# A change to a kernel

A Trainium2 kernel in raw Bass. Each change is traced through the code before it is run; then its result is given, and at the end why.

## The inputs

The reference program's inputs, by name, type and shape:

~~~text
x: float32 [4, 128, 128]
ctx_1024: float32 [4, 2048, 128]
mask_BxS2_bk0: bool [4, 2048]
L0_xattn_g1: float32 [128]
L0_xattn_b1: float32 [128]
L0_xattn_g2: float32 [128]
L0_xattn_b2: float32 [128]
L0_xattn_Wq: float32 [128, 1024]
L0_xattn_Wkv: float32 [128, 2048]
L0_xattn_Wout: float32 [1024, 128]
L0_attn_w_qkv: float32 [384, 128]
L0_attn_w_proj: float32 [128, 128]
L0_attn_b_proj: float32 [128]
L0_ffn_router_w: float32 [128, 8]
L0_ffn_expert_bias: float32 [8]
L0_ffn_w1: float32 [8, 128, 128]
L0_ffn_w2: float32 [8, 128, 128]
L0_ffn_w3: float32 [8, 128, 128]
L0_ffn_sw1: float32 [128, 128]
L0_ffn_sw2: float32 [128, 128]
L0_ffn_sw3: float32 [128, 128]
L1_attn_Wq: float32 [128, 128]
L1_attn_bq: float32 [128]
L1_attn_Wk: float32 [128, 128]
L1_attn_bk: float32 [128]
L1_attn_Wv: float32 [128, 128]
L1_attn_bv: float32 [128]
L1_attn_Wo: float32 [128, 128]
L1_attn_bo: float32 [128]
L1_attn_rel_bias: float32 [32, 16]
L1_attn_W1: float32 [128, 128]
L1_attn_b1: float32 [128]
L1_attn_W2: float32 [128, 128]
L1_attn_b2: float32 [128]
L1_ffn_shared_w1: float32 [256, 128]
L1_ffn_shared_w2: float32 [128, 256]
L1_ffn_expert_w1: float32 [8, 256, 128]
L1_ffn_expert_w2: float32 [8, 128, 256]
L1_ffn_router_w: float32 [8, 128]
L1_ffn_ln_gamma: float32 [128]
L1_ffn_ln_beta: float32 [128]
~~~

## The kernel

This version passes the check below. Parts that the changes do not touch are left out, as marked.

~~~python
from contextlib import ExitStack
import numpy as np
import concourse.bass as bass
from concourse import mybir
F32 = mybir.dt.float32
F32R = mybir.dt.float32r
BF16 = mybir.dt.bfloat16
U8 = mybir.dt.uint8
U32 = mybir.dt.uint32
ALU = mybir.AluOpType
ACT = mybir.ActivationFunctionType
AX = mybir.AxisListType
P = 128
B = 4
CTX = 2048
CT = CTX // P
KT = CT + 1
H, DH = 16, 64
NQ = 4
QH = H // NQ
QC = QH * P
PASSES = B * NQ
TILES = PASSES * KT
E = 8
FE = 2 * (E + 1)
HA = 16
# ... lines 27 to 29 left out
SETUP_SLOTS = ([[("wv", 0), ("wv", 1)], [("wv", 2), ("wv", 3)]]
               + [[("wvo", i), ("wvo", i + 1)] for i in range(0, 8, 2)]
               + [[("wT", 0), ("wT", 1)], [("rel", 0), ("wT", 2)], []] + [[("bias", i)] for i in range(4)]
               + [[], [], [], [("scale", 0)], [("scale", 1)]] + [[("tern", i)] for i in range(27)]
               + [[("w1T", i), ("w2T", i)] for i in range(5)] + [[("store", 0)]])
TAIL_SLOTS = [
    [("ln", 0)], [("a_norm", 0)], [("a_hT", 0)], [("a_qkv", 0)], [("a_mask", 0)], [],
# ... lines 37 to 45 left out
    [("e_norm", 0)], [("e_hT", 0)], [("e_qkv", 0)], [("e_turn", 0)], [("e_keys", 0)], [("e_v", 0)],
# ... lines 47 to 52 left out
SETUP_STEPS = sum(SETUP_SLOTS, [])
TAIL_STEPS = sum(TAIL_SLOTS, [])
QUIET = {"rel", "scale", "tern", "store", "ln", "a_norm", "a_mask", "a_ln", "a_soft", "a_square", "f_norm", "f_silu", "f_pick", "f_gate",
         "x_norm", "x_exp", "e_norm", "e_turn", "e_keys", "e_att", "e_back", "g_norm", "g_silu", "g_pick", "g_out"}
EARLY_FILLS = [("wk", i) for i in range(4)] + [("wq", i) for i in range(2)]
SETUP_FILLS = EARLY_FILLS + [s for s in SETUP_STEPS if s[0] not in QUIET]
TAIL_FILLS = [s for s in TAIL_STEPS if s[0] not in QUIET]
def setup_fill(name, i):
# ... lines 61 to 70 stand in the diff
    if k:
        slots[1], slots[2] = [("y", k - 1, 0)], [("y", k - 1, 1)]
# ... lines 73 to 99 stand in the diff
    LOW_COUNTS[_n] = sum(low_engine(_m) == low_engine(_n) for _m in range(1, _n + 1))
assert FIRST_TAIL_SLOT + len(TAIL_SLOTS) <= NQ * KT and len(SETUP_SLOTS) <= NQ * KT
LN_A, LN_F, LN_C, LN_E, LN_Z, LN_Z2, LN_G = range(7)
LNS = 7
def build(nc, A, out):
    with ExitStack() as ctx:
# ... lines 106 to 115 left out
        con = sb("con", [P, 2 * P + HA + 4 + E])
# ... lines 117 to 129 left out
        half = sb("half", [P, KT])
# ... lines 131 to 135 left out
        rw0 = sb("rw0", [P, E])
        ebias = sb("ebias", [P, E])
# ... lines 138 to 143 left out
        tern_dram = nc.dram_tensor("ternary_weights", (2, P, FE * P), F32, kind="Internal").ap()
        xf = sb("xf", [P, KT, P])
        xh = sb("xh", [P, KT, P], F32R)
        xl = sb("xl", [P, KT, P], F32R)
        xTh = sb("xTh", [P, 2, KT * P], F32R)
        xTl = sb("xTl", [P, 2, KT * P], F32R)
        latT = sb("latT", [P, P])
        masku = sb("masku", [P, CT], U8)
        maskb = sb("maskb", [P, 2, KT])
        maskbb = sb("maskbb", [P, CT], BF16)
        maskrow = sb("maskrow", [P, CTX], BF16)
        stats = sb("stats", [P, KT, 6])
        mv = sb("mv", [P, KT, 2])
        veps = sb("veps", [P, KT])
        rstd = sb("rstd", [P, KT])
# ... lines 159 to 161 left out
        Qh = sb("Qh", [P, 2, QH, 2, P], F32R)
        Ql = sb("Ql", [P, 2, QH, 2, P], F32R)
        mxs = sb("mxs", [P, QH, 5])
        nm = sb("nm", [P, QH])
        crow = sb("crow", [QH, 2, 2, P])
        low_sum = sb("low_sum", [QH, 2, P])
        lrow = sb("lrow", [QH, 2, 2, P], F32R)
# ... lines 169 to 175 left out
        arena = sb("arena", [P, 3 * FE * P])
        ar = [arena[:, FE * P * i:FE * P * (i + 1)] for i in range(3)]
# ... lines 178 to 188 left out
        sc8 = sb("sc8", [P, 6, E])
        idx = sb("idx", [P, E], U32)
        idf = sb("idf", [P, E])
# ... lines 192 to 199 left out
        tern = [sb("tern1", [P, 3, FE]), sb("tern2", [P, 3, E + 1])]
        fwa = ar[2].rearrange("p (w e n) -> p w e n", w=2, e=E + 1)
        fwb = ar[1][:, (E + 1) * P:].rearrange("p (e n) -> p e n", e=E + 1)
# ... lines 203 to 226 left out
        mx_full = sem("mx_full")
# ... lines 228 to 230 left out
        k_xf = sem("keys_normalised")
        k_one = sem("keys_ones_set")
        k_split = sem("keys_split")
        k_h = sem("high_part_done")
# ... lines 235 to 251 left out
        t_silu = sem("tail_silu_done")
        u_ready = sem("swiglu_products_ready")
# ... lines 254 to 260 left out
        def tile(k, i):
            return KT * k + i + 1
        def place(n):
            return (n - 1) // KT, (n - 1) % KT
# ... lines 265 to 268 left out
        def mx_done(ins, step):
            return ins.then_inc(mx_free[MX_NUMBER[step] % 2], 1)
        def mx_wait_done(eng, step):
            n = MX_NUMBER[step]
            eng.wait_ge(mx_free[n % 2], n // 2 + 1)
        def tl_done(ins, fill):
            return ins.then_inc(tl_free[fill % 2], 1)
# ... lines 276 to 279 left out
        def low(eng, n):
            eng.wait_ge(s_ph, n)
            if n > 3:
                eng.wait_ge(s_pv, n - 3)
            eng.tensor_tensor(probl[:, n % 3, :], prob[:, n % 3, :], probh[:, n % 3, :].bitcast(F32),
                              ALU.subtract).then_inc(s_pl[low_engine(n)], 1)
        def low_wait_done(eng, n):
            eng.wait_ge(s_pl[low_engine(n)], LOW_COUNTS[n])
# ... lines 288 to 292 left out
        def tail_copy_out(eng, tl, name, i):
            copy = eng.copy if on_act(name, i) else eng.tensor_copy
            if name == "f_h":
                m = min(2, E + 1 - 2 * i)
                pre = ar[0].rearrange("p (w e t) -> p w e t", w=2, e=E + 1)
                return copy(pre[:, :, 2 * i:2 * i + m, :], tl[:, :].rearrange("p (w e t) -> p w e t", w=2, e=2)[:, :, 0:m, :])
            m = P * min(4, FE - 4 * i) if name == "g_h" else 512
            place = {"x_c": 1, "x_p": 1, "e_p": 2, "g_h": 0}[name]
            return copy(ar[place][:, 512 * i:512 * i + m], tl[:, 0:m])
        def high_count(step):
            return 1 + [s for s in MX_ORDER if s[0] in ("key", "Q")].index(step)
        block = ctx.enter_context(nc.Block())
# ... lines 305 to 311 stand in the diff
            if b >= 3:
                sp.wait_ge(d_out, 16 * (b - 2))
            sp.dma_start(xs[:, b % 3, :], A["x"][b]).then_inc(d_x, 16)
        @block.sync
        def _(sp):
# ... lines 317 to 323 left out
            for i, n in enumerate(("L0_attn_w_proj", "L1_attn_Wq", "L1_attn_Wk", "L1_attn_Wv", "L1_attn_Wo",
                                   "L1_attn_W1", "L1_attn_W2")):
                sp.dma_start(wn[:, 3 + i, :], A[n]).then_inc(d_wn, 16)
            sp.dma_start(wn[0:E, 10, :], A["L1_ffn_router_w"]).then_inc(d_wn, 16)
# ... lines 328 to 331 left out
            for dst, n in ((ebias[:, :], "L0_ffn_expert_bias"), (bproj[:, :], "L0_attn_b_proj"), (bqkv[:, 0, :], "L1_attn_bq"),
                           (bqkv[:, 1, :], "L1_attn_bk"), (bqkv[:, 2, :], "L1_attn_bv"), (b_o[:, :], "L1_attn_bo"),
                           (b_2[:, :], "L1_attn_b2")):
                sp.dma_start(dst, A[n].partition_broadcast(P)).then_inc(d_brd, 16)
            def mx_step(step):
                name, k, i = step
                q = [a[0:1, k % 2, :, :, :].rearrange("o h v q -> o h (v q)").bitcast(F32) for a in (Qh, Ql)]
                if name == "max" and i == 2:
                    mx_wait_done(sp, ("Q", k, 0))
                    mx_wait_done(sp, ("Q", k, 1))
                    if k:
                        sp.wait_ge(m_rows, k)
                    for part in range(2):
                        sp.dma_start(crow[:, part, :, :].rearrange("h v q -> h (v q)"), q[part]).then_inc(d_crow, 16)
                elif name == "mT":
                    sp.wait_ge(m_rows, k + 1)
                    for part in range(2):
                        sp.dma_start(q[part], lrow[:, part, :, :].rearrange("h v q -> h (v q)").bitcast(F32)).then_inc(d_row, 16)
            def setup(name, i):
                if name == "wT" and i == 0:
                    tl_wait_done(sp, setup_fill("wvo", 7))
                    w1v = w1q.rearrange("p (t d) -> p t d", d=P)
                    sp.dma_start(w1v[:, 0:2 * E, :],
                                 A["L1_ffn_expert_w1"].rearrange("e (c p) d -> p (e c) d", p=P)).then_inc(d_l1, 16)
                    sp.dma_start(w1v[:, 2 * E:FE, :], A["L1_ffn_shared_w1"].rearrange("(c p) d -> p c d", p=P)).then_inc(d_l1, 16)
                    sp.dma_start(w2q[:, 0:2 * E * P].rearrange("p (e f) -> p e f", e=E),
                                 A["L1_ffn_expert_w2"].rearrange("e d f -> d e f")).then_inc(d_l1, 16)
                    sp.dma_start(w2q[:, 2 * E * P:], A["L1_ffn_shared_w2"]).then_inc(d_l1, 16)
                elif name == "store":
                    for j, (w, src) in enumerate((("w1T", w1q), ("w2T", w2q))):
                        tl_wait_done(sp, setup_fill(w, 4))
                        sp.dma_start(tern_dram[j], src).then_inc(d_tern, 16)
            def tail(b, name, i):
                if (name, i) == ("a_s", 3):
                    tail_read(sp, b, "a_s", 3)
                    for w, (n, m) in enumerate((("L0_ffn_w1", "L0_ffn_sw1"), ("L0_ffn_w3", "L0_ffn_sw3"))):
                        sp.dma_start(fwa[:, w, 0:E, :], A[n].rearrange("e d h -> d e h")).then_inc(d_fwa, 16)
                        sp.dma_start(fwa[:, w, E, :], A[m]).then_inc(d_fwa, 16)
                elif name == "a_pv":
                    tail_read(sp, b, "a_pv")
                    sp.dma_start(fwb[:, 0:E, :], A["L0_ffn_w2"].rearrange("e d h -> d e h")).then_inc(d_fwb, 16)
                    sp.dma_start(fwb[:, E, :], A["L0_ffn_sw2"]).then_inc(d_fwb, 16)
                elif (name, i) == ("f_h", 4):
                    tail_read(sp, b, "f_h", 4)
                    sp.dma_start(ar[2][:, 0:CTX].rearrange("p (t d) -> p t d", d=P),
                                 A["ctx_1024"][b].rearrange("(p t) d -> p t d", t=CT)).then_inc(d_raw, 16)
# ... lines 378 to 386 left out
            for step in pass_steps(0):
                mx_step(step)
            for n in range(1, TILES + 1):
                k, i = place(n)
                b, q = divmod(k, NQ)
                if q == 0 and i == 2 and b + 1 < B:
                    load_batch(sp, b + 1)
                for step in mx_slots(k)[i]:
                    mx_step(step)
                for step in beside(SETUP_SLOTS if b == 0 else TAIL_SLOTS, KT * q + i):
# ... lines 397 to 401 left out
        def _(pe):
# ... lines 403 to 408 left out
            def setup(name, i):
# ... lines 410 to 426 left out
                elif name == "wT":
                    if i == 0:
                        pe.wait_ge(d_wn, 16 * 9)
                    for j in range(4 * i, min(4 * i + 4, 11)):
# ... lines 431 to 433 left out
                        else:
                            last = pe.transpose(tl[:, o:o + E], wn[0:E, j, :], ident[0:E, 0:E])
# ... lines 436 to 441 left out
                else:
                    pe.wait_ge(c_tern, 1)
                    w = w1q if name == "w1T" else w2q
                    for j in range(4 * i, min(4 * i + 4, FE)):
                        last = pe.transpose(tl[:, P * (j - 4 * i):P * (j - 4 * i) + P], w[:, P * j:P * j + P], ident)
                last.then_inc(tl_full, 1)
            def mx_step(step):
# ... lines 449 to 459 stand in the diff
                    pe.wait_ge(m_nm, k + 1)
                if n > 1:
                    pe.wait_ge(mx_free[n % 2], n // 2)
                if name == "key":
                    for t in range(4 * i, min(4 * i + 4, KT)):
                        last = pe.transpose(mx[:, P * (t - 4 * i):P * (t - 4 * i) + P], xf[:, t, :], ident)
                elif name == "mask":
# ... lines 467 to 473 left out
                elif name == "Q":
                    for v in range(2):
                        for j in range(2):
                            c, r = 2 * (k % NQ) + j, 64 * i
                            o = 256 * v + P * j
                            last = mm(mx[:, o:o + P], wkT[r:r + 64, c, v, :], qT[r:r + 64, c, :])
                elif name == "max":
                    hh, c = divmod(i, 4)
                    last = mm(mx[:, :], Qh[:, k % 2, hh, 0, :], xTh[:, k // NQ % 2, 512 * c:512 * c + 512])
                elif name == "lat":
                    for hh in range(QH):
                        last = mm(mx[:, P * hh:P * hh + P], Qh[:, k % 2, hh, 1, :], xTh[:, k // NQ % 2, CTX:])
                elif name == "mT":
                    last = pe.transpose(mx[0:QH, 0:P], nm[:, :], ident)
                else:
                    for j in range(2):
                        hh = 2 * i + j
                        o = mx[:, (P + 1) * j:(P + 1) * (j + 1)]
                        mm(o, oc[:, P * hh:P * hh + P], wvo[:, QH * (k % NQ) + hh, 0, :], True, False)
                        last = mm(o, ol[:, P * hh:P * hh + P], wvo[:, QH * (k % NQ) + hh, 1, :], False, True)
                last.then_inc(mx_full, 1)
            def scores(n):
                k, i = place(n)
                if n > 2:
                    pe.wait_ge(s_exp, n - 2)
                if i == 0:
                    pe.wait_ge(d_row, 32 * (k + 1))
                v = 0 if i < CT else 1
                qh, ql = (q[:, k % 2, :, v, :] for q in (Qh, Ql))
                kh, kl = (x[:, k // NQ % 2, P * i:P * i + P] for x in (xTh, xTl))
                o = ps_s[n % 2][:, :]
                mm(o, kh, ql, True, False)
                mm(o, kl, qh, False, False)
                mm(o, kh, qh, False, True).then_inc(s_full, 1)
            def values(n):
                k, i = place(n)
                low_wait_done(pe, n)
                if k % NQ == 0 and i % 4 == 0:
                    pe.wait_ge(k_split, 5 * (k // NQ) + i // 4 + 1)
                if i in (0, CT) and k:
                    pe.wait_ge(s_oc, 2 * k - 1 + (i == CT))
                first, stop = i in (0, CT), i in (CT - 1, CT)
                o = ps_o[i == CT][:, :]
# ... lines 517 to 520 left out
            def tail(b, name, i):
# ... lines 522 to 548 left out
                elif name == "f_log":
                    tail_read(pe, b, "f_hT")
                    last = mm(tl[:, 0:E], hT, rw0[:, :])
                elif name == "f_h":
                    pe.wait_ge(d_fwa, 64 * (b + 1))
                    for e in range(2 * i, min(2 * i + 2, E + 1)):
                        for w in range(2):
# ... lines 556 to 562 stand in the diff
                elif name == "x_hT":
                    pe.wait_ge(h_ready, 6 * b + 3)
                    last = pe.transpose(tl[:, 0:P], h, ident)
                elif name == "x_c":
                    pe.wait_ge(d_raw, 16 * (b + 1))
# ... lines 568 to 580 left out
                elif name == "x_o":
                    tail_read_both(pe, b, "x_p", 3)
                    for t in range(CT):
                        last = mm(tl[:, 0:P], ar[1][:, P * t:P * t + P], ar[2][:, P * t:P * t + P], t == 0, t == CT - 1)
# ... lines 585 to 627 left out
                elif name == "g_log":
                    tail_read(pe, b, "g_hT")
                    last = mm(tl[:, 0:E], hT, wT[:, 10, 0:E])
                elif name == "g_h":
                    pe.wait_ge(d_w1, 16 * (b + 1))
# ... lines 633 to 639 stand in the diff
                            j = 2 * e + c
                            o = P * (e - 3 * i)
                            last = mm(tl[:, o:o + P], ar[0][:, P * j:P * j + P], w2T[:, j, :], c == 0, c == 1)
                last.then_inc(tl_full, 1)
            pe.wait_ge(d_w0, 48)
# ... lines 645 to 658 stand in the diff
                values(n)
                for step in steps[(len(steps) + 1) // 2:]:
                    mx_step(step)
                slot = KT * (k % NQ) + i
                for step in beside(SETUP_SLOTS if k < NQ else TAIL_SLOTS, slot):
                    setup(*step) if k < NQ else tail(k // NQ - 1, *step)
            for i in range(2):
                mx_step(("y", PASSES - 1, i))
# ... lines 667 to 669 left out
        def _(act):
            chain = [0]
            def link(ins):
                chain[0] += 1
                ins.then_inc(a_chain, 1)
                act.wait_ge(a_chain, chain[0])
            def setup(name, i):
# ... lines 677 to 680 left out
                if name in ("wk", "wv"):
                    dst = wkT if name == "wk" else wvT
                    ins = act.copy(dst[:, 2 * i:2 * i + 2, :, :].rearrange("p c v d -> p (c v d)"), tl[:, :])
                elif name == "wq":
                    ins = act.mul(wq2[:, 512 * i:512 * i + 512], tl[:, :], 1.0 / DH ** 0.5)
                elif name == "wvo":
                    v, par, g = i // 4, i // 2 % 2, i % 2
                    h0 = 8 * g + par
                    ins = act.copy(wvo[:, h0:h0 + 7:2, v, 0:P], tl[:, :].rearrange("p (j d) -> p j d", j=4))
                elif name == "wT":
                    if i < 2:
                        ins = act.copy(wT[:, 4 * i:4 * i + 4, :].rearrange("p s c -> p (s c)"), tl[:, :])
                    else:
                        act.copy(wT[:, 8:10, :].rearrange("p s c -> p (s c)"), tl[:, 0:256])
                        ins = act.copy(wT[:, 10, 0:E], tl[:, 256:256 + E])
                elif name == "bias":
                    ins = act.copy(relB[:, :, 32 * i:32 * i + 32], tl[:, :].rearrange("p (k h) -> p h k", h=HA))
                else:
                    m = P * min(4, FE - 4 * i)
                    ins = act.copy((w1q if name == "w1T" else w2q)[:, 512 * i:512 * i + m], tl[:, 0:m])
                tl_done(ins, setup_fill(name, i))
            def mx_step(step):
                name, k, i = step
                mx = mx_of(step)
                if name == "key":
                    c = slice(512 * i, 512 * i + P * min(4, KT - 4 * i))
                    mx_read(act, step)
                    act.copy(xTh[:, k % 2, c], mx[:, 0:c.stop - c.start]).then_inc(k_h, 1)
                elif name == "mask":
                    mx_read(act, step)
                    mx_done(act.copy(maskrow[:, 512 * i:512 * i + 512], mx[:, :]), step)
                elif name == "q":
                    mx_read(act, step)
                    mx_done(act.copy(qT[:, 4 * i:4 * i + 4, :].rearrange("p c q -> p (c q)"), mx[:, :]), step)
                elif name == "Q":
                    mx_read(act, step)
                    act.copy(Qh[:, k % 2, i:i + 3:2, :, :].rearrange("p j v q -> p v j q"), mx[:, :].rearrange("p (v j q) -> p v j q", v=2, j=2)).then_inc(k_h, 1)
            def expo(n):
                k, i = place(n)
                act.wait_ge(s_full, n)
                if n > 3:
                    low_wait_done(act, n - 3)
                act.activation(prob[:, n % 3, :], ps_s[n % 2][:, :], ACT.Exp,
                               bias=maskb[:, k // NQ % 2, i:i + 1]).then_inc(s_exp, 1)
            def high(n):
                act.wait_ge(s_exp, n)
                if n > 3:
                    act.wait_ge(s_pv, n - 3)
                act.copy(probh[:, n % 3, :], prob[:, n % 3, :]).then_inc(s_ph, 1)
            def sums(k, which):
                act.wait_ge(s_pv, tile(k, CT - 1 + which))
                if k:
                    mx_read(act, ("y", k - 1, 1))
                act.copy((oc, ol)[which][:, :], ps_o[which][:, :]).then_inc(s_oc, 1)
            def exp_set():
                act.preload_act_table_set("natural_log_exp_and_others")
            def tail(b, name, i):
# ... lines 738 to 748 left out
                    act.wait_ge(t_soft, 4 * b + i + 1)
                    act.activation(ar[1][:, 512 * i:512 * i + 512], ar[0][:, 512 * i:512 * i + 512],
                                   ACT.Square).then_inc(t_square, 1)
                elif name in ("f_log", "g_log"):
                    tail_read(act, b, name)
# ... lines 754 to 760 stand in the diff
                    for c in (2 * i, 2 * i + 1):
                        a = ar[0][:, 512 * c:512 * c + 512]
                        act.activation(a, a, ACT.Exp, bias=st[:, 0:1], accum_out=st[:, 8 + c:9 + c]).then_inc(t_sexp, 1)
                elif name == "e_s":
                    tl = tlb[tail_fill(b, name, i) % 2]
                    act.wait_ge(e_mx, 4 * b + i + 1)
                    for g in range(4):
                        c = 4 * i + g
                        ins = act.activation(ar[0][:, P * c:P * c + P], tl[:, P * g:P * g + P], ACT.Exp,
                                             bias=s16[:, 0, c:c + 1], accum_out=s16[:, 1, c:c + 1])
# ... lines 771 to 777 stand in the diff
            act.dma_start(wq_sb, A["L0_xattn_Wq"]).then_inc(d_w0, 16)
            act.dma_start(wout_sb, A["L0_xattn_Wout"].rearrange("(c p) n -> p c n", p=P)).then_inc(d_w0, 16)
            act.wait_ge(d_con, 16)
# ... lines 781 to 797 stand in the diff
                    sums(k - 1, 1)
                for step in mx_slots(k)[i]:
                    mx_step(step)
                slot = KT * (k % NQ) + i
                for step in beside(SETUP_SLOTS if k < NQ else TAIL_SLOTS, slot):
                    setup(*step) if k < NQ else tail(k // NQ - 1, *step)
# ... lines 804 to 807 left out
        def _(dve):
            chain = [0]
            def link(ins):
                chain[0] += 1
                ins.then_inc(v_chain, 1)
                dve.wait_ge(v_chain, chain[0])
            def affine_matrices():
# ... lines 815 to 817 left out
                for v in range(2):
                    link(dve.tensor_scalar(tt[:, v, :], ident, cols[:, v:v + 1], None, ALU.mult))
                    link(dve.tensor_copy(tt[:, v, 0:1], cols[:, 2 + v:3 + v]))
                    ins = dve.tensor_scalar(tt[0:1, v, 1:P], ones[0:1, 1:P], cols[0:1, v:v + 1], -1.0, ALU.mult, ALU.mult)
                    if v == 0:
                        link(ins)
                ins.then_inc(c_tt, 1)
            def setup(name, i):
# ... lines 826 to 828 left out
                s3, w, width = ((tern[0], w1q, P), (tern[1], w2q, 2 * P))[i]
                link(dve.tensor_reduce(s3[:, 0, :], w.rearrange("p (t d) -> p t d", d=width), AX.X, ALU.add,
                                       apply_absolute_value=True))
                link(dve.tensor_scalar(s3[:, 0, :], s3[:, 0, :], 1.0 / width, 1e-5, ALU.mult, ALU.max))
                link(dve.reciprocal(s3[:, 1, :], s3[:, 0, :]))
                dve.tensor_scalar(s3[:, 2, :], s3[:, 0, :], -1.0, None, ALU.mult).then_inc(c_scale, 1)
            def key_stats(b, t):
                if t == 0:
                    dve.wait_ge(d_ctx, 32 * (b + 1))
                ins = dve.bn_stats(stats[:, t, :], xf[:, t, :])
                if t == CT - 1:
                    link(ins)
            def key_variance(b):
                for t in range(CT):
                    ins = dve.bn_aggr(mv[:, t, :], stats[:, t, :])
                link(ins)
                dve.tensor_scalar(veps[:, 0:CT], mv[:, 0:CT, 1], EPS, None, ALU.add).then_inc(k_var, 1)
            def key_normalise(b, t):
                if t == 0:
                    dve.wait_ge(k_rstd, 3 * b + 3)
                ins = dve.tensor_scalar(xf[:, t, :], xf[:, t, :], mv[:, t, 0:1], rstd[:, t:t + 1], ALU.subtract, ALU.mult)
                if t == CT - 1:
                    ins.then_inc(k_xf, 1)
            def latent_stats(b, which):
                if which == 0:
                    dve.wait_ge(d_x, 16 * (b + 1))
                link(dve.bn_stats(stats[:, CT, :], (xs[:, b % 3, :], lnx[:, :])[which]))
                link(dve.bn_aggr(mv[:, CT, :], stats[:, CT, :]))
                dve.tensor_scalar(veps[:, CT:KT], mv[:, CT, 1:2], EPS, None, ALU.add).then_inc(k_var, 1)
# ... lines 858 to 867 stand in the diff
                dve.tensor_tensor(xl[:, ts, :], xf[:, ts, :], xh[:, ts, :].bitcast(F32), ALU.subtract).then_inc(k_split, 1)
            def mx_step(step):
                name, k, i = step
                mx = mx_of(step)
                if name == "key":
                    dve.wait_ge(k_h, high_count(step))
                    c = slice(512 * i, 512 * i + P * min(4, KT - 4 * i))
                    if i == 4:
                        dve.tensor_copy(latT[:, :], mx[:, 0:P])
                    mx_done(dve.tensor_tensor(xTl[:, k % 2, c], mx[:, 0:c.stop - c.start], xTh[:, k % 2, c].bitcast(F32),
                                              ALU.subtract), step)
                elif name == "Q":
                    dve.wait_ge(k_h, high_count(step))
                    mx_done(dve.tensor_tensor(Ql[:, k % 2, i:i + 3:2, :, :].rearrange("p j v q -> p v j q"), mx[:, :].rearrange("p (v j q) -> p v j q", v=2, j=2),
                                              Qh[:, k % 2, i:i + 3:2, :, :].rearrange("p j v q -> p v j q").bitcast(F32), ALU.subtract), step)
                elif name == "max":
                    hh, c = divmod(i, 4)
                    mx_read(dve, step)
                    mx_done(dve.tensor_tensor_reduce(junk[:, MX_NUMBER[step] % 2, :], mx[:, :], maskrow[:, 512 * c:512 * c + 512], 1.0, -3.0e38,
                                                     ALU.add, ALU.max, mxs[:, hh, c:c + 1]), step)
                elif name == "lat":
                    mx_read(dve, step)
                    mx_done(dve.tensor_reduce(mxs[:, :, 4], mx[:, :].rearrange("p (h k) -> p h k", h=QH), AX.X, ALU.max), step)
                    mx_wait_done(dve, step)
                    mx_wait_done(dve, ("max", k, 4 * QH - 1))
                    dve.tensor_reduce(nm[:, :], mxs[:, :, :], AX.X, ALU.max, negate=True).then_inc(m_nm, 1)
                elif name == "mT":
                    mx_read(dve, step)
                    dve.wait_ge(d_crow, 32 * (k + 1))
                    link(dve.tensor_tensor(low_sum[:, :, :], crow[:, 0, :, :], crow[:, 1, :, :], ALU.add))
                    mx_done(dve.tensor_tensor(low_sum[:, :, :], low_sum[:, :, :],
                                              mx[0:QH, 0:P].unsqueeze(1).to_broadcast([QH, 2, P]), ALU.add), step)
                    mx_wait_done(dve, step)
                    if k:
                        dve.wait_ge(d_row, 32 * k)
                    link(dve.tensor_copy(lrow[:, 0, :, :], low_sum[:, :, :]))
                    dve.tensor_tensor(lrow[:, 1, :, :], low_sum[:, :, :], lrow[:, 0, :, :].bitcast(F32),
                                      ALU.subtract).then_inc(m_rows, 1)
                elif name == "y":
                    x = xs[:, k // NQ % 3, :]
                    y = mx[:, 0:2 * (P + 1)].rearrange("p (j c) -> p j c", j=2)
                    mx_read(dve, step)
                    link(dve.reciprocal(rl[:, :], y[:, :, P]))
                    link(dve.scalar_tensor_tensor(x, y[:, 0, 0:P], rl[:, 0:1], x, ALU.mult, ALU.add))
                    mx_done(dve.scalar_tensor_tensor(x, y[:, 1, 0:P], rl[:, 1:2], x, ALU.mult, ALU.add), step)
                    mx_wait_done(dve, step)
            def stats_of(b, which, src, eps=EPS):
                link(dve.bn_stats(lst[:, :], src))
                link(dve.bn_aggr(lmv[:, :], lst[:, :]))
                dve.tensor_scalar(lve[:, :], lmv[:, 1:2], eps, None, ALU.add).then_inc(ln_var, 1)
            def norm(b, which, src, dst):
                dve.wait_ge(ln_rstd, LNS * b + which + 1)
                return dve.tensor_scalar(dst, src, lmv[:, 0:1], lrs[:, 0:1], ALU.subtract, ALU.mult)
            def tail(b, name, i):
# ... lines 922 to 928 left out
                def done(ins):
                    tl_done(ins, fill)
# ... lines 931 to 951 left out
                elif name == "a_pv":
# ... lines 953 to 955 left out
                    done(dve.tensor_tensor(o128.rearrange("p (h j) -> p h j", j=8), y[:, :, 0:8],
                                           s16[:, 1, :].unsqueeze(2).to_broadcast([P, HA, 8]), ALU.mult))
# ... lines 958 to 966 left out
                elif name in ("f_log", "g_log"):
                    dve.tensor_reduce(st[:, 0:1], tl[:, 0:E], AX.X, ALU.max, negate=True)
                    done(dve.tensor_copy(sc8[:, 0, :], tl[:, 0:E]))
                elif name in ("f_h", "x_c", "x_p", "e_p", "g_h"):
                    done(tail_copy_out(dve, tl, name, i))
                elif name == "f_pick":
                    dve.wait_ge(t_sexp, 6 * b + 1)
                    link(dve.reciprocal(st[:, 2:3], st[:, 1:2]))
                    link(dve.tensor_scalar(sc8[:, 2, :], sc8[:, 1, :], st[:, 2:3], None, ALU.mult))
                    link(dve.tensor_tensor(sc8[:, 3, :], sc8[:, 2, :], ebias[:, :], ALU.add))
                    link(dve.max(sc8[:, 4, :], sc8[:, 3, :]))
                    link(dve.max_index(idx[:, :], sc8[:, 4, :], sc8[:, 3, :]))
                    link(dve.tensor_copy(idf[:, :], idx[:, :]))
                    link(dve.tensor_scalar(sc8[:, 5, :], iota, idf[:, 0:1], None, ALU.is_equal))
# ... lines 981 to 989 stand in the diff
                        if e < E:
                            ins = dve.scalar_tensor_tensor(x, y, sc8[:, 0, e:e + 1], x, ALU.mult, ALU.add)
                        else:
                            ins = dve.tensor_tensor(x, y, x, ALU.add)
                        if e < 3 * i + 2:
                            link(ins)
                    done(ins)
# ... lines 997 to 1003 left out
                elif name == "x_o":
                    link(dve.tensor_reduce(st[:, 1:2], st[:, 8:12], AX.X, ALU.add))
                    link(dve.reciprocal(st[:, 2:3], st[:, 1:2]))
                    done(dve.scalar_tensor_tensor(x, tl[:, 0:P], st[:, 2:3], x, ALU.mult, ALU.add))
# ... lines 1008 to 1025 left out
                elif name == "e_att":
                    tail_read(dve, b, "e_s", i)
                    link(dve.reciprocal(rc[:, 4 * i:4 * i + 4], s16[:, 1, 4 * i:4 * i + 4]))
                    for c in range(4 * i, 4 * i + 4):
                        n4, g = divmod(c, 4)
                        a = ar[0][:, P * c:P * c + P]
                        ins = dve.scalar_tensor_tensor(a, a, rc[:, c:c + 1], relB[:, 4 * g + n4, :], ALU.mult, ALU.add)
                    ins.then_inc(e_att, 1)
# ... lines 1034 to 1051 left out
                elif name == "g_hT":
                    done(dve.tensor_scalar(hT, tl[:, 0:P], cols[:, 4:5], cols[:, 5:6], ALU.mult, ALU.add))
                elif name == "g_pick":
                    dve.wait_ge(t_sexp, 6 * b + 6)
                    link(dve.reciprocal(st[:, 2:3], st[:, 1:2]))
                    link(dve.tensor_scalar(sc8[:, 2, :], sc8[:, 1, :], st[:, 2:3], None, ALU.mult))
# ... lines 1058 to 1060 left out
                    link(dve.scalar_tensor_tensor(sc8[:, 0, :], iota, idf[:, 0:1], sc8[:, 2, :], ALU.is_equal, ALU.mult))
                elif name == "g_out":
                    dve.sem_inc(x_done, 1)
            affine_matrices()
            for which in range(2):
                latent_stats(0, which)
                latent_normalise(0, which)
# ... lines 1068 to 1085 stand in the diff
                if b + 1 < B:
                    if q == 1 and i < CT:
                        key_stats(b + 1, i)
                    if q == 1 and i == CT:
                        key_variance(b + 1)
                    if q == 2 and i < CT:
# ... lines 1092 to 1100 left out
                slot = KT * q + i
                for step in beside(SETUP_SLOTS if b == 0 else TAIL_SLOTS, slot):
                    setup(*step) if b == 0 else tail(b - 1, *step)
            for i in range(2):
                mx_step(("y", PASSES - 1, i))
# ... lines 1106 to 1108 left out
        def _(pool):
            chain = [0]
            def link(ins):
                chain[0] += 1
                ins.then_inc(g_chain, 1)
                pool.wait_ge(g_chain, chain[0])
            def mask(b):
                pool.wait_ge(d_ctx, 32 * (b + 1))
                if b > 1:
                    pool.wait_ge(s_exp, tile(NQ * (b - 1), -1))
                pool.tensor_scalar(maskb[:, b % 2, 0:CT], masku[:, :], -1.0, NEG, ALU.add, ALU.mult).then_inc(k_mask, 1)
                pool.tensor_scalar(maskbb[:, :], masku[:, :], -1.0, NEG, ALU.add, ALU.mult).then_inc(k_mask, 1)
            def key_power(b, which):
# ... lines 1122 to 1130 stand in the diff
                    left = relb[:, 1, :]
                    link(pool.tensor_copy(relparts[:, 0, :], relb[:, 0, :]))
                    link(pool.tensor_tensor(left, relb[:, 0, :], relparts[:, 0, :], ALU.subtract))
                    link(pool.tensor_copy(relparts[:, 1, :], left))
                    link(pool.tensor_tensor(left, left, relparts[:, 1, :], ALU.subtract))
# ... lines 1136 to 1139 left out
                if name != "tern":
                    return
                pool.wait_ge(c_scale, 2)
                s3, w, width, j = (tern[0], w1q, P, t) if t < FE else (tern[1], w2q, 2 * P, t - FE)
                a = w[:, width * j:width * j + width]
                s, inv, neg = (s3[:, c, j:j + 1] for c in range(3))
                link(pool.tensor_scalar(a, a, inv, MAGIC, ALU.mult, ALU.add))
                link(pool.tensor_scalar(a, a, -MAGIC, s, ALU.add, ALU.mult))
                ins = pool.tensor_scalar(a, a, s, neg, ALU.min, ALU.max)
                link(ins) if t < 26 else ins.then_inc(c_tern, 1)
            def power(b, which):
                pool.wait_ge(ln_var, LNS * b + which + 1)
                pool.tensor_tensor(lrs[:, :], lve[:, :], half[:, 0:1], ALU.pow).then_inc(ln_rstd, 1)
            def tail(b, name, i):
                if name == "ln":
                    power(b, i)
                elif name == "a_mask":
# ... lines 1157 to 1159 left out
                    for c in range(0, HA, 4):
                        pool.tensor_tensor(ar[2][:, P * c:P * c + 512].rearrange("p (h q) -> p h q", h=4),
                                           qk[:, 0:P].unsqueeze(1).to_broadcast([P, 4, P]),
                                           hmask[:, c:c + 4].unsqueeze(2).to_broadcast([P, 4, P]), ALU.mult).then_inc(t_mask, 1)
                elif name == "e_keys":
                    pool.wait_ge(e_kt, b + 1)
                    for n4 in range(4):
                        c = 512 + P * n4
                        pool.tensor_tensor(ar[2][:, 512 * n4:512 * n4 + 512].rearrange("p (g k) -> p g k", g=4),
                                           ar[1][:, c:c + P].unsqueeze(1).to_broadcast([P, 4, P]),
                                           gmask.unsqueeze(2).to_broadcast([P, 4, P]), ALU.mult).then_inc(e_kx, 1)
            pool.memset(zero[:, :], 0.0)
            pool.memset(ones[:, :], 1.0).then_inc(c_pool, 1)
            pool.memset(half[:, :], -0.5)
            for j in range(2):
                pool.memset(maskb[:, j, CT:KT], 0.0)
# ... lines 1176 to 1190 stand in the diff
                        mask(b + 1)
# ... lines 1192 to 1199 stand in the diff
            for step in TAIL_STEPS:
                tail(B - 1, *step)
_INS = ['x', 'ctx_1024', 'mask_BxS2_bk0', 'L0_xattn_g1', 'L0_xattn_b1', 'L0_xattn_g2', 'L0_xattn_b2', 'L0_xattn_Wq',
        'L0_xattn_Wkv', 'L0_xattn_Wout', 'L0_attn_w_qkv', 'L0_attn_w_proj', 'L0_attn_b_proj', 'L0_ffn_router_w',
        'L0_ffn_expert_bias', 'L0_ffn_w1', 'L0_ffn_w2', 'L0_ffn_w3', 'L0_ffn_sw1', 'L0_ffn_sw2', 'L0_ffn_sw3',
# ... lines 1205 to 1208 left out
def constants():
    con = np.zeros((P, 2 * P + HA + 4 + E), np.float32)
# ... lines 1211 to 1215 left out
    con[:, 2 * P + HA + 4:] = np.arange(E)
# ... lines 1217 to 1230 left out
    given.update(con=con, onehot=onehot)
# ... lines 1232 to 1239 left out
~~~

## The check

Each version is built for the chip and then run in the instruction-level simulator with its race detector on. The run must end, and the outputs must be finite and agree with the reference within bounds. A version can fail by a data race, a semaphore race, a deadlock, NaN or inf, wrong values, a read of memory that it has not written, or a refusal by the build. The simulator fills memory that was never written with NaN and refuses most reads of bytes that still belong to an earlier tile.

## Change 1, to the kernel above

~~~diff
--- before.py
+++ after.py
@@ -61,10 +61,12 @@
     return SETUP_FILLS.index((name, i)) + 1
 def tail_fill(b, name, i=0):
     return len(SETUP_FILLS) + b * len(TAIL_FILLS) + TAIL_FILLS.index((name, i)) + 1
-def key_steps(b):
-    return [("key", b, i) for i in range(5)] + [("mask", b, i) for i in range(4)] + [("q", b, i) for i in range(2)]
+def latent_steps(b):
+    return [("mask", b, i) for i in range(4)] + [("key", b, CT // 4)] + [("q", b, i) for i in range(2)]
 def pass_steps(k):
-    return ([("Q", k, i) for i in range(2)] + [("max", k, i) for i in range(4 * QH)] + [("lat", k, 0), ("mT", k, 0)])
+    keys = [("key", k // NQ, i) for i in range(CT // 4)] if k % NQ == 0 else []
+    return ([("Q", k, i) for i in range(2)] + keys + [("max", k, i) for i in range(4 * QH)]
+            + [("lat", k, 0), ("mT", k, 0)])
 def mx_slots(k):
     slots = [[] for _ in range(KT)]
     last = 11
@@ -73,27 +75,29 @@
     if k + 1 < PASSES:
         todo = pass_steps(k + 1)
         if (k + 1) % NQ == 0:
-            todo = key_steps((k + 1) // NQ) + todo
+            todo = latent_steps((k + 1) // NQ) + todo
         for j, step in enumerate(todo[:-1]):
             slots[j * last // len(todo[:-1])].append(step)
         slots[last].append(todo[-1])
     return slots
-MX_ORDER = key_steps(0) + pass_steps(0)
+MX_ORDER = latent_steps(0) + pass_steps(0)
 for _k in range(PASSES):
     for _slot in mx_slots(_k):
         MX_ORDER += _slot
 MX_ORDER += [("y", PASSES - 1, 0), ("y", PASSES - 1, 1)]
 MX_NUMBER = {step: n for n, step in enumerate(MX_ORDER)}
+LEAD = 3
 FIRST_TAIL_SLOT = 3
 def beside(slots, slot):
     first = FIRST_TAIL_SLOT if slots is TAIL_SLOTS else 0
     at = slot - first
     return slots[at] if 0 <= at < len(slots) else []
 def low_engine(n):
-    slot = (n - 2) % (NQ * KT)
-    steps = [] if n == 1 else beside(SETUP_SLOTS if n - 2 < NQ * KT else TAIL_SLOTS, slot)
-    before = [] if n <= 2 else beside(SETUP_SLOTS if n - 3 < NQ * KT else TAIL_SLOTS, (n - 3) % (NQ * KT))
-    slow = any(name in ("tern", "a_mask", "e_keys") for name, _ in steps + before)
+    if n < LEAD:
+        return n % 2
+    slots = [m for m in (n - LEAD, n - LEAD - 1) if m >= 0]
+    steps = sum([beside(SETUP_SLOTS if m < NQ * KT else TAIL_SLOTS, m % (NQ * KT)) for m in slots], [])
+    slow = any(name in ("tern", "a_mask", "e_keys") for name, _ in steps)
     return 0 if slow else n % 2
 LOW_COUNTS = {}
 for _n in range(1, TILES + 1):
@@ -305,7 +309,7 @@
         def load_batch(sp, b):
             if b:
                 sp.wait_ge(k_split, 5 * b)
-                mx_wait_done(sp, ("key", b - 1, 4))
+                mx_wait_done(sp, ("key", b - 1, CT // 4 - 1))
                 sp.wait_ge(k_mask, 2 * b)
             sp.dma_start(xf[:, 0:CT, :], A["ctx_1024"][b].rearrange("(p t) d -> p t d", t=CT)).then_inc(d_ctx, 16)
             sp.dma_start(masku[:, :], A["mask_BxS2_bk0"][b].rearrange("(p t) -> p t", t=CT)).then_inc(d_ctx, 16)
@@ -449,11 +453,15 @@
                 name, k, i = step
                 n = MX_NUMBER[step]
                 mx = mx_of(step)
+                if name == "key" and i == CT // 4:
+                    pe.wait_ge(k_one, 2 * k + 1)
                 if name == "key" and i == 0:
-                    pe.wait_ge(k_one, k + 1)
+                    pe.wait_ge(k_one, 2 * k + 2)
                 if name == "mask" and i == 0:
                     pe.wait_ge(k_mask, 2 * k + 2)
                     pe.wait_ge(c_id, 1)
+                if name == "q" and i == 0:
+                    mx_wait_done(pe, ("key", k, CT // 4))
                 if name == "y" and i == 0:
                     pe.wait_ge(s_oc, 2 * k + 2)
                 if name == "mT":
@@ -556,7 +564,7 @@
                             o = 256 * w + P * (e - 2 * i)
                             last = mm(tl[:, o:o + P], fwa[:, w, e, :], hT)
                 elif name == "f_y":
-                    pe.wait_ge(u_ready, b + 1)
+                    pe.wait_ge(u_ready, 3 * b + i + 1)
                     pe.wait_ge(d_fwb, 32 * (b + 1))
                     for e in range(3 * i, 3 * i + 3):
                         last = mm(tl[:, P * (e - 3 * i):P * (e - 3 * i) + P], ar[0][:, P * e:P * e + P], fwb[:, e, :])
@@ -633,7 +641,7 @@
                     for j in range(4 * i, min(4 * i + 4, FE)):
                         last = mm(tl[:, P * (j - 4 * i):P * (j - 4 * i) + P], w1T[:, j, :], hT)
                 elif name == "g_y":
-                    pe.wait_ge(t_silu, 2 * b + 2)
+                    pe.wait_ge(t_silu, 6 * b + 4 + i)
                     pe.wait_ge(d_w2, 16 * (b + 1))
                     for e in range(3 * i, 3 * i + 3):
                         for c in range(2):
@@ -645,14 +653,14 @@
             pe.wait_ge(c_tt, 1)
             for step in EARLY_FILLS:
                 setup(*step)
-            for step in key_steps(0) + pass_steps(0):
+            for step in latent_steps(0) + pass_steps(0):
                 mx_step(step)
-            scores(1)
-            scores(2)
+            for n in range(1, LEAD + 1):
+                scores(n)
             for n in range(1, TILES + 1):
                 k, i = place(n)
-                if n + 2 <= TILES:
-                    scores(n + 2)
+                if n + LEAD <= TILES:
+                    scores(n + LEAD)
                 steps = mx_slots(k)[i]
                 for step in steps[:(len(steps) + 1) // 2]:
                     mx_step(step)
@@ -754,7 +762,8 @@
                     act.activation(sc8[:, 1, :], sc8[:, 0, :], ACT.Exp, bias=st[:, 0:1], accum_out=st[:, 1:2]).then_inc(t_sexp, 1)
                 elif name == "f_silu":
                     tail_read_both(act, b, "f_h", 4)
-                    act.activation(ar[1][:, 0:(E + 1) * P], ar[0][:, 0:(E + 1) * P], ACT.Silu).then_inc(t_silu, 1)
+                    for c in range(0, (E + 1) * P, 3 * P):
+                        act.activation(ar[1][:, c:c + 3 * P], ar[0][:, c:c + 3 * P], ACT.Silu).then_inc(t_silu, 1)
                     exp_set()
                 elif name == "x_exp":
                     act.wait_ge(t_smx, b + 1)
@@ -771,7 +780,8 @@
                     tl_done(ins, tail_fill(b, name, i))
                 elif name == "g_silu":
                     tail_read_both(act, b, "g_h", 4)
-                    act.activation(ar[0][:, :], ar[0][:, :], ACT.Silu).then_inc(t_silu, 1)
+                    for c in range(0, FE * P, 6 * P):
+                        act.activation(ar[0][:, c:c + 6 * P], ar[0][:, c:c + 6 * P], ACT.Silu).then_inc(t_silu, 1)
                     exp_set()
             exp_set()
             act.dma_start(wkv_sb, A["L0_xattn_Wkv"]).then_inc(d_w0, 16)
@@ -781,17 +791,18 @@
             act.copy(identb[:, :], ident).then_inc(c_id, 1)
             for step in EARLY_FILLS:
                 setup(*step)
-            for step in key_steps(0) + pass_steps(0):
+            for step in latent_steps(0) + pass_steps(0):
                 mx_step(step)
-            expo(1)
-            high(1)
-            expo(2)
+            for n in range(1, LEAD + 1):
+                expo(n)
+                if n < LEAD:
+                    high(n)
             for n in range(1, TILES + 1):
                 k, i = place(n)
-                if n + 1 <= TILES:
-                    high(n + 1)
-                if n + 2 <= TILES:
-                    expo(n + 2)
+                if n + LEAD - 1 <= TILES:
+                    high(n + LEAD - 1)
+                if n + LEAD <= TILES:
+                    expo(n + LEAD)
                 if i == CT:
                     sums(k, 0)
                 if i == 0 and k:
@@ -858,10 +869,11 @@
             def latent_normalise(b, which):
                 src, dst = ((xs[:, b % 3, :], lnx[:, :]), (lnx[:, :], xf[:, CT, :]))[which]
                 dve.wait_ge(k_rstd, 3 * b + 1 + which)
-                link(dve.tensor_scalar(dst, src, mv[:, CT, 0:1], rstd[:, CT:KT], ALU.subtract, ALU.mult))
+                ins = dve.tensor_scalar(dst, src, mv[:, CT, 0:1], rstd[:, CT:KT], ALU.subtract, ALU.mult)
+                ins.then_inc(k_xf, 1) if which else link(ins)
             def key_split(b, j):
                 ts = slice(4 * j, min(4 * j + 4, KT))
-                dve.wait_ge(k_one, b + 1)
+                dve.wait_ge(k_one, 2 * b + 2)
                 if b:
                     dve.wait_ge(s_pv, tile(NQ * b - 1, ts.stop - 1))
                 link(dve.tensor_copy(xh[:, ts, :], xf[:, ts, :]))
@@ -981,9 +993,11 @@
                     link(dve.scalar_tensor_tensor(sc8[:, 5, :], iota, idf[:, 1:2], sc8[:, 5, :], ALU.is_equal, ALU.add))
                     link(dve.tensor_tensor(sc8[:, 0, :], sc8[:, 5, :], sc8[:, 2, :], ALU.mult))
                 elif name == "f_gate":
-                    dve.wait_ge(t_silu, 2 * b + 1)
                     w = (E + 1) * P
-                    dve.tensor_tensor(ar[0][:, 0:w], ar[1][:, 0:w], ar[0][:, w:2 * w], ALU.mult).then_inc(u_ready, 1)
+                    for j, c in enumerate(range(0, w, 3 * P)):
+                        dve.wait_ge(t_silu, 6 * b + j + 1)
+                        dve.tensor_tensor(ar[0][:, c:c + 3 * P], ar[1][:, c:c + 3 * P], ar[0][:, w + c:w + c + 3 * P],
+                                          ALU.mult).then_inc(u_ready, 1)
                 elif name in ("f_y", "g_y"):
                     for e in range(3 * i, 3 * i + 3):
                         y = tl[:, P * (e - 3 * i):P * (e - 3 * i) + P]
@@ -1068,18 +1082,21 @@
             for t in range(CT):
                 key_stats(0, t)
             key_variance(0)
+            for step in latent_steps(0) + pass_steps(0)[0:2]:
+                mx_step(step)
             for t in range(CT):
                 key_normalise(0, t)
-            for step in key_steps(0):
+            for step in pass_steps(0)[2:]:
                 mx_step(step)
-            for step in pass_steps(0):
-                mx_step(step)
+            for n in range(1, LEAD):
+                if low_engine(n) == 0:
+                    low(dve, n)
             for j in range(5):
                 key_split(0, j)
             for n in range(1, TILES + 1):
                 k, i = place(n)
-                if n + 1 <= TILES and low_engine(n + 1) == 0:
-                    low(dve, n + 1)
+                if n + LEAD - 1 <= TILES and low_engine(n + LEAD - 1) == 0:
+                    low(dve, n + LEAD - 1)
                 for step in mx_slots(k)[i]:
                     mx_step(step)
                 b, q = divmod(k, NQ)
@@ -1122,9 +1139,9 @@
                 pool.wait_ge(k_var, 3 * b + which + 1)
                 c = slice(0, CT) if which == 2 else slice(CT, KT)
                 pool.tensor_tensor(rstd[:, c], veps[:, c], half[:, c], ALU.pow).then_inc(k_rstd, 1)
-            def key_ones(b):
-                pool.wait_ge(k_xf, b + 1)
-                pool.memset(xf[:, :, 0:1], 1.0).then_inc(k_one, 1)
+            def key_ones(b, which):
+                pool.wait_ge(k_xf, 2 * b + which + 1)
+                pool.memset(xf[:, CT:KT, 0:1] if which == 0 else xf[:, 0:CT, 0:1], 1.0).then_inc(k_one, 1)
             def setup(name, t):
                 if name == "rel":
                     pool.wait_ge(d_rel, 96)
@@ -1176,15 +1193,19 @@
             pool.memset(v9[:, :, 8:9], 1.0)
             link(pool.memset(wvo[:, :, :, P:P + 1], 0.0))
             link(pool.memset(wvo[0:1, :, :, P:P + 1], 1.0))
+            for which in range(2):
+                key_power(0, which)
+            key_ones(0, 0)
             mask(0)
-            for which in range(3):
-                key_power(0, which)
-            key_ones(0)
-            low(pool, 1)
+            key_power(0, 2)
+            key_ones(0, 1)
+            for n in range(1, LEAD):
+                if low_engine(n) == 1:
+                    low(pool, n)
             for n in range(1, TILES + 1):
                 k, i = place(n)
-                if n + 1 <= TILES and low_engine(n + 1) == 1:
-                    low(pool, n + 1)
+                if n + LEAD - 1 <= TILES and low_engine(n + LEAD - 1) == 1:
+                    low(pool, n + LEAD - 1)
                 b, q = divmod(k, NQ)
                 if b + 1 < B:
                     if q == 1 and i == CT:
@@ -1192,8 +1213,10 @@
                         key_power(b + 1, 2)
                     if q == 1 and i in (3, 6):
                         key_power(b + 1, i // 6)
+                    if q == 1 and i == 8:
+                        key_ones(b + 1, 0)
                     if q == 2 and i == CT - 1:
-                        key_ones(b + 1)
+                        key_ones(b + 1, 1)
                 slot = KT * q + i
                 for step in beside(SETUP_SLOTS if b == 0 else TAIL_SLOTS, slot):
                     setup(*step) if b == 0 else tail(b - 1, *step)
~~~

### Trace

1. The diff in order.
- `latent_steps(b)` gives mask 0-3, key 4, q 0-1. `pass_steps(k)` places keys 0-3 after Q when k % 4 == 0. `MX_ORDER`, `mx_free` parities and `high_count` follow.
- `LEAD = 3`; `low_engine` is re-indexed; `s_pl` counts follow.
- `load_batch` waits for key 3 instead of key 4.
- PE: key 4 waits `k_one` 2k+1, key 0 waits 2k+2, q 0 waits for key 4.
- `u_ready` becomes three per batch, `t_silu` six. `f_silu`, `f_gate` and `g_silu` are cut in three (arena thirds 0 and 1).
- PE, ACT, DVE and Pool run scores, expo, high and low one tile further ahead (`ps_s`, `prob`, `probh`, `probl`).
- `latent_normalise(.,1)` increments `k_xf` instead of linking; `key_ones` is split in two; the prologues are reordered; a Pool call is added at q 1, i 8.

2. Step numbers. Batch start has 7 + 2 + 4 + 16 + 2 = 31 steps, as the old 11 + 20. With `last` = 11, 30 steps go to slots j*11//30: mask 0-2 in slot 0; mask 3, key 4 and q 0 in slot 1, beside y 0; mT in slot 11. All engines take the same list, and each list is complete.

3. Does mask 0 of the next batch overwrite `maskrow` while DVE still reads it? Let mask 0 be N: mT is N-1, lat N-2, max 15 N-3, max 12 N-6. PE waits for N-2 before mask 0, waited for N-3 before mT, and for each older one before that. ACT writes only after `mx_full` for N, so every max is done. `maskbb` is rewritten by Pool after `d_ctx`, whose load follows key 3 done, and the masks precede key 3. Both close.

4. `latT`. DVE copies it in key 4, then issues the `mx_done` subtraction. q 0 is the very next step, so the usual n-2 wait would cover mask 3, not key 4. The added `mx_wait_done(pe, ("key", k, CT // 4))` covers key 4. The other parity shows mask 3 on ACT done, and ACT ran the early fills first, so `wq2` is covered as well.

5. Q and max. Q 0 reads `qT` c = 0, 1, written by q 0, which is its n-2 step. With max 0 = M, keys 0-3 are M-4..M-1. Max 0 waits for key 2, and key 0 was waited for before key 2; max 1 waits for key 3; max 2 and 3 come later. Q 0 and Q 1 precede the keys, so `Qh` is complete. `lat` uses key 4, much older. `k_h` is incremented by ACT in the `MX_ORDER` order of key and Q steps, which `high_count` recomputes.

6. `xf` handshakes. DVE increments `k_xf` after the latent and after key 15: 1, 2 in batch 0, then 3, 4. Pool waits 1, then 2, and raises `k_one` likewise. The memsets touch `xf[:, 16, 0]` and `xf[:, 0:16, 0]`. The first touches none of `key_normalise`'s tiles. The dropped link: the next DVE readers of `xf` tile 16 are in `key_split`, which waits `k_one` 2b+2, itself after `k_xf`. Loading the next batch overwrites tiles 0-15 only, so key 3 plus `k_split` 5b is the right wait; tile 16 is rewritten by DVE, which already handled key 4.

7. Prologue. Pool does power 0, power 1, ones 0, mask, power 2, ones 1. DVE publishes `k_var` 1 and 2 while waiting `k_rstd` 1 and 2, then 3 from `key_variance`, before its latent MX steps. Those need masks (Pool `k_mask` 2) and key 4 (`k_one` 1), neither needing a later DVE act. `key_normalise` then waits `k_rstd` 3, and PE stands at key 0 for `k_one` 2. No cycle. `half` was set before the linked `wvo` memsets, so Pool has waited past it.

8. Lead, first trips. PE scores 1, 2, then 3 after `s_exp` 1 in bank 1. ACT: expo 1, high 1, expo 2, high 2, expo 3. Low 1 is on Pool and low 2 on DVE, before `key_split`; low 2 needs only ACT's high 2, and scores do not need `k_split`. Trip 1: scores 4 waits `s_exp` 2, high 3 has a fresh slot, expo 4 waits for low 1 and reuses `prob` slot 1. Correct.

9. Middle trip n. High n+2 writes slot (n-1) % 3 after `s_pv` n-1. Expo n+3 writes slot n % 3 after low n; high n is earlier on ACT. Low n+2 waits `s_ph` n+2 and `s_pv` n-1. Scores n+3 overwrites the bank of n+1 after `s_exp` n+1. Values n-1 belongs to PE's trip n-1 and needs low n-1, issued in trip n-3. So trip n never needs a later trip: no cycle.

10. Pass edges. The first score of pass k+1 is now issued at i = 14 and needs `d_row`; mT is in slot 11. `sums(k,0)` at i = 16 waits `s_pv` of tile 15, one trip back. Values at i = 0 needs `s_oc` 2k-1, given by ACT's previous trip. Q of pass k+1 overwrites the `Qh` half of k-1 only after PE's later Q matmul, so its scores are past. Last trips: the guards stop at `TILES`, each tile appearing once on each list.

11. Is `low_engine` in line with where low is issued? Low n is issued in trip n-2, slot n-3, which equals `n - LEAD`; the preceding slot is n-4. PE and ACT use only `LOW_COUNTS`, built from the same function; each `s_pl` has one incrementing engine.

12. Silu pieces. `f_silu`: 9 tiles in 3 chunks; `g_silu`: 18 in 3; six increments a batch. Gate j waits 6b+j+1, reads `ar[1]` chunk j, writes `ar[0]` chunk j. ACT may be reading `ar[0]` chunk j+1, which is disjoint; the right factor lies at w+c. f_y i reads experts 3i..3i+2 after `u_ready` 3b+i+1. g_y i reads j = 6i..6i+5 after 6b+4+i. `fwb` starts at 9P, clear of the chunks. Exact.

13. Pool's `key_ones(b+1, 0)` at q 1, i 8 needs DVE's `latent_normalise(b+1, 1)`. Its slot is in lines 1092 to 1100, left out. Pool has already issued lows up to that trip + 2, so DVE can go about two trips beyond; powers at i 3 and 6 suggest the latent is near. The printed lines show no cycle.

14. Weighing. No fault found. The riskiest new access is PE's read of `latT` one step after key 4, closed by the added wait for key 4; the `key_ones` slot is the remaining unseen point. The forecast is that the run ends with matching values.

Verdict before the run: it passes the check (chance of passing: 87 in 100).

### Result

The version passed the check.

## Why change 1 passed

A near version failed with a data race:

~~~text
RaceCondition: Single-core race (core 0)
WRITE(latT) without proper synchronization with prior op READ(latT) which is PE instruction #31, but this WRITE is only synchronized with PE instructions through #27.
Prior Instruction I-351 :  PE Matmult out=[dt.float32@mx1_set+384:[[512, 128], [1, 128]]] in=[dt.float32@latT_set:[[128, 128], [1, 128]], dt.float32@wq2_set+384:[[1024, 128], [1, 128]]] start_tensor_calc=True stop_tensor_calc=True tile_size=(128, 128) tile_position=(0, 0)  update:S[mx_full]++1
Current Instruction I-7707 : DVE TensorCopy wait:S[high_part_done]>=1 out=[dt.float32@latT_set:[[128, 128], [1, 128]]] in=[dt.float32@mx0_set:[[512, 128], [1, 128]]] 
~~~

From that version to this one:

~~~diff
--- before.py
+++ after.py
@@ -461,4 +461,6 @@
                     pe.wait_ge(k_mask, 2 * k + 2)
                     pe.wait_ge(c_id, 1)
+                if name == "q" and i == 0:
+                    mx_wait_done(pe, ("key", k, CT // 4))
                 if name == "y" and i == 0:
                     pe.wait_ge(s_oc, 2 * k + 2)
~~~

The new order puts `("q", b, 0)` directly after `("key", b, CT // 4)`, and q reads `latT`, which DVE writes in key 4. In batch 0 the masks are steps 0 to 3, key 4 is 4 and q 0 is 5. The ordinary PE wait `n // 2` for step 5 is `mx_free[1] >= 2`, which counts masks 1 and 3 and does not cover key 4. The added `mx_wait_done(pe, ("key", k, CT // 4))` waits `mx_free[0] >= 3`. DVE reaches that in key 4's subtraction, issued after the `latT` copy on its FIFO queue. In the older order the four masks stood between key 4 and q 0 and gave that cover.

The near version lacks exactly that line. Its message pairs a PE matmul reading `latT` and `wq2` into `mx1_set+384`, the last of q 0's four, with DVE's copy from `mx0_set` into `latT`, held only by `high_part_done>=1`. That count is key 4's high part, so it proves the transpose (likely PE #27) but not matmul #31. The checker saw the read first: q could use `latT` before the copy. The deciding rule comes from the code and the message: a PE read needs a wait that covers the write that feeds it.

On a chip. No chip run of this version is shown, and a pass in the simulator leaves that open.

The trace in hindsight. Step 4 decided it: it named the same pair as the near version's message, and the wait that the near version lacks.

Step 5 is false for later batches: it says `qT` was "written by q 0, which is its n-2 step". There slot 2 holds y 1, q 1, Q 0, Q 1, so Q 0's n-2 step is y 1 and q 0 is n-3. The order still holds, because q 1's own wait covers q 0. In batch 0 the words are true.

Step 13 rested on left-out lines and on "powers at i 3 and 6 suggest the latent is near"; the pass settles that doubt for the simulator. No second fault was named.

To carry over. When steps that share two alternating PSUM buffers are reordered, recount for each step which earlier steps its buffer wait covers. Where a step reads SBUF written by the step just before it, look for an explicit wait on that step.
